# A change to a kernel

A Trainium2 kernel in raw Bass. Each change is traced through the code before it is run; then its result is given, and at the end why.

## The inputs

From the reference program:

~~~python
kernel_name = 'mk_prb_d1_jaxref_r4_f7dfc9'
_drawn_inputs = setup_inputs
def setup_inputs(seed: int=0):
    np.random.seed(seed)
    _w = jnp.asarray
    def _L0_attn_setup():
        import jax, jax.numpy as jnp
        import numpy as np
        B, S, D, H = (2, 512, 512, 16)
        HD = D // H
        def _alibi_slopes(num_heads):
            ratio = 2.0 ** (-8.0 / num_heads)
            return ratio ** jnp.arange(1, num_heads + 1, dtype=jnp.float32)
        key = jax.random.key(seed)
        ks = jax.random.split(key, 9)
        sd = 1.0 / np.sqrt(D)
        inp = {'x': jax.random.normal(ks[0], (B, S, D), dtype=jnp.float32)}
        for i, name in enumerate(['Wq', 'Wk', 'Wv', 'Wo']):
            inp[name] = jax.random.normal(ks[1 + i], (D, D), dtype=jnp.float32) * sd
        for i, name in enumerate(['bq', 'bk', 'bv', 'bo']):
            inp[name] = jax.random.normal(ks[5 + i], (D,), dtype=jnp.float32) * 0.02
        return inp
    _L0_attn_in = _L0_attn_setup()
    def _L0_ffn_setup():
        import jax, jax.numpy as jnp
        import numpy as np
        E = 8
        TOP_K = 2
        D = 512
        F_E = 2048 // E
        EPS = 1e-06
        SCALE = E / TOP_K
        key = jax.random.key(seed)
        ks = jax.random.split(key, 6)
        B, S = (2, 512)
        std = 0.02
        return {'hidden_states': jax.random.normal(ks[0], (B, S, D), jnp.float32), 'router_w': jax.random.normal(ks[1], (E, D), jnp.float32) * std, 'norm_w': jnp.ones((D,), jnp.float32), 'gate_w': jax.random.normal(ks[2], (E, D, F_E), jnp.float32) * std, 'up_w': jax.random.normal(ks[3], (E, D, F_E), jnp.float32) * std, 'down_w': jax.random.normal(ks[4], (E, F_E, D), jnp.float32) * std}
    _L0_ffn_in = _L0_ffn_setup()
    _d = {'L0_attn_x': _L0_attn_in['x'], 'L0_attn_Wq': _L0_attn_in['Wq'], 'L0_attn_bq': _L0_attn_in['bq'], 'L0_attn_Wk': _L0_attn_in['Wk'], 'L0_attn_bk': _L0_attn_in['bk'], 'L0_attn_Wv': _L0_attn_in['Wv'], 'L0_attn_bv': _L0_attn_in['bv'], 'L0_attn_Wo': _L0_attn_in['Wo'], 'L0_attn_bo': _L0_attn_in['bo'], 'L0_ffn_router_w': _L0_ffn_in['router_w'], 'L0_ffn_norm_w': _L0_ffn_in['norm_w'], 'L0_ffn_gate_w': _L0_ffn_in['gate_w'], 'L0_ffn_up_w': _L0_ffn_in['up_w'], 'L0_ffn_down_w': _L0_ffn_in['down_w']}
    _x0 = _d['L0_attn_x']
    _d['L0_attn_x'] = jax.random.normal(jax.random.fold_in(jax.random.key(seed), 1), (2, 2048, 512), dtype=_x0.dtype)
    del _x0
    return _d
def setup_inputs(seed=0):
    import zlib
    import numpy as np
    out = dict(_drawn_inputs(seed))
    spreads = {'L0_ffn_norm_w': (1.0, 0.2)}
    factors = {'L0_attn_bq': 8.0, 'L0_attn_bk': 8.0, 'L0_attn_bv': 3.213, 'L0_attn_bo': 3.144}
    for name, (base, spread) in spreads.items():
        noise = np.random.default_rng([zlib.crc32(name.encode()), seed]).standard_normal(out[name].shape)
        drawn = base * np.exp(spread * noise) if base else spread * noise
        out[name] = jnp.asarray(drawn.astype(out[name].dtype))
    for name, factor in factors.items():
        out[name] = (out[name] * factor).astype(out[name].dtype)
    return out
~~~

## The kernel

This version passes the check below. Parts that the changes do not touch are left out, as marked.

~~~python
from contextlib import ExitStack
import concourse.bass as bass
from concourse import mybir
F32 = mybir.dt.float32
F32R = mybir.dt.float32r
BF16 = mybir.dt.bfloat16
I32 = mybir.dt.int32
U32 = mybir.dt.uint32
ACT = mybir.ActivationFunctionType
ALU = mybir.AluOpType
AX = mybir.AxisListType
P = 128
B, S, D, H = 2, 2048, 512, 16
HD = D // H
E, TOP_K = 8, 2
F = 2048 // E
T = B * S
TT = T // P
# ... lines 19 to 21 left out
CH = 512
# ... lines 23 to 27 left out
NMT = (TOP_K * T + E * (P - 1)) // P
LN_EPS, RMS_EPS = 1e-5, 1e-6
MOE_SCALE = E / TOP_K
SCALE = float(HD) ** -0.5
NEG = -float(2 ** 100)
# ... lines 33 to 81 left out
assert LOOPS * HEADS_RING == NH - 2
def low_count(h, u):
    return NSPLIT * h + sum(SPLIT[:u + 1])
VS = 3 * HD
STEPS_PER_PAIR = 34
class Links:
    def __init__(self, eng, sem):
        self.eng, self.sem, self.base, self.n = eng, sem, 0, 0
    def __call__(self, ins):
        self.n += 1
        ins.then_inc(self.sem, 1)
        self.eng.wait_ge(self.sem, self.base + self.n)
def attention_and_experts(nc, x, Wq, bq, Wk, bk, Wv, bv, Wo, bo, rwT, nw, gate_w, up_w, down_w,
                          cst, rows, alibi, spread, token_pairs, no_pairs, no_rows, out):
    with ExitStack() as top:
        def dram(name, shape, dt):
            return nc.dram_tensor(name, shape, dt).ap()
        q_hi_d, q_lo_d = dram("q_hi_d", [B, D, S], F32), dram("q_lo_d", [B, D, S], F32)
        k_hi_d, k_lo_d = dram("k_hi_d", [B, D, S], F32), dram("k_lo_d", [B, D, S], F32)
        ctx_d = dram("ctx_d", [B * D, S], F32)
        weight_sums_d = dram("weight_sums_d", [NH, S], F32)
        inverse_d = dram("inverse_d", [2, NH, S], F32)
        bias_d = dram("bias_d", [H, 2, S], F32)
        xn_d = dram("xn_d", [T + P, D], F32)
        list_d = dram("list_d", [NMT * P, 2], I32)
        v_d = dram("v_d", [B, H, P, QT * VS], F32)
        def sb(ctx, name, shape, dt):
            return ctx.enter_context(nc.sbuf_tensor(name, shape, dt))
        def ps(ctx, name, shape, dt=F32):
            return ctx.enter_context(nc.psum_tensor(name, shape, dt))
        def sem(ctx, name):
            return ctx.enter_context(nc.semaphore(name))
        consts = sb(top, "consts", [P, 5, P], F32)
        ident, triu, ones = consts[:, 0, :], consts[:, 3, :], consts[:, 4, :]
        mask_r = sb(top, "mask_r", [P, 3, P], BF16)
        ident_r, mask_m, mask_s = mask_r[:, 0, :], mask_r[:, 1, :], mask_r[:, 2, :]
        rows_c = sb(top, "rows_c", [P, E + NMT + 1], F32)
        top_val = sb(top, "top_val", [P, TT, 8], F32)
# ... lines 120 to 125 stand in the diff
            lists = sb(late, "lists", [P, NMT, 2], I32)
            w_hi = sb(late, "gu_hi", [P, E, KD, 2 * F], F32R)
            w_lo = sb(late, "gu_lo", [P, E, KD, 2 * F], F32R)
            output(nc, sb, ps, sem, locals())
            experts(nc, sb, ps, sem, locals())
def project(nc, sb, ps, sem, t):
    x = t["x"]
    consts, mask_r, ident = t["consts"], t["mask_r"], t["ident"]
    top_val, top_idx = t["top_val"], t["top_idx"]
    NJ = 2 * G + TPC
    BANKS = 4
    QK_RING = 4
    with ExitStack() as ctx:
        w_raw = sb(ctx, "w_raw", [P, KD, D], F32)
        w_hi = sb(ctx, "w_hi", [P, 3, KD, D], F32R)
        w_lo = sb(ctx, "w_lo", [P, 3, KD, D], F32R)
        rw_raw = sb(ctx, "rw_raw", [P, KD, E], F32)
        nw_col = sb(ctx, "nw_col", [P, KD], F32)
        rw = sb(ctx, "rw", [P, KD, 2 * E], F32R)
        b_col = sb(ctx, "b_col", [P, 2, G], F32)
        bv_row = sb(ctx, "bv_row", [P, D], F32)
        al_raw = sb(ctx, "al_raw", [H, CH], F32)
        al = sb(ctx, "al", [H, 2, CH], F32R)
        xs = sb(ctx, "xs", [P, 2, TPC, D], F32)
        x_hi = sb(ctx, "x_hi", [P, 2, KD, CH], F32R)
        x_lo = sb(ctx, "x_lo", [P, 2, KD, CH], F32R)
        qk_hi = sb(ctx, "qk_hi", [P, QK_RING, CH], F32R)
        qk_lo = sb(ctx, "qk_lo", [P, QK_RING, CH], F32R)
        v_raw = sb(ctx, "v_raw", [P, TPC, D], F32)
        v_rows = sb(ctx, "v_rows", [P, 2, H, TPC, VS], F32R)
        squares = sb(ctx, "squares", [P, D], F32)
        stats = sb(ctx, "stats", [P, TPC, 6], F32)
        mv = sb(ctx, "mv", [P, TPC, 2], F32)
        ve = sb(ctx, "ve", [P, TPC], F32)
        sd = sb(ctx, "sd", [P, TPC], F32)
        rstd = sb(ctx, "rstd", [P, TPC], F32)
        newton = sb(ctx, "newton", [P, TPC], F32)
        ssq = sb(ctx, "ssq", [P, TPC], F32)
# ... lines 164 to 207 left out
        def x_rows(c):
            return x[bass.ds(c * CH, CH), :].rearrange("(j p) d -> p j d", p=P)
        @block.sync
        def _(sp):
# ... lines 212 to 235 left out
            def chunk(c, par, load):
                sp.wait_ge(xn_ready, TPC * (c + 1))
                sp.dma_start(t["xn_d"][bass.ds(c * CH, CH), :].rearrange("(j p) d -> p j d", p=P),
                             xs[:, par]).then_inc(xn_stored[par], 16)
                for g in range(2 * G):
# ... lines 241 to 243 left out
                    cols = bass.ds((c % (NCH // B)) * CH, CH)
                    for d, s in ((hi_d, qk_hi), (lo_d, qk_lo)):
                        dst = d[bass.ds(c // (NCH // B), 1), rows, cols].rearrange("a r n -> (a r) n")
# ... lines 247 to 253 left out
                dst = t["v_d"][bass.ds(c // (NCH // B), 1), :, :, bass.ds((c % (NCH // B)) * TPC * VS, TPC * VS)]
                sp.dma_start(dst.rearrange("a h p n -> p (a h) n"),
                             v_rows[:, par].rearrange("p h j n -> p h (j n)").bitcast(F32)).then_inc(v_stored[par], 16)
            with nc.sync.Fori(0, NCH // 2 - 1) as i:
# ... lines 258 to 269 left out
        def _(pool):
            for a in range(S // CH):
# ... lines 272 to 276 left out
                nc.gpsimd.tensor_tensor(al[:, 1], al_raw[:, :], al[:, 0].bitcast(F32), ALU.subtract).then_inc(al_ready, 1)
# ... lines 278 to 280 left out
            def v_low(c, par, j):
                pool.wait_ge(v_high_ready, TPC * c + j + 1)
                nc.gpsimd.tensor_tensor(v_rows[:, par, :, j, 2 * HD:VS], v_raw[:, j].rearrange("p (h w) -> p h w", h=H),
                                        v_rows[:, par, :, j, 0:HD].bitcast(F32), ALU.subtract).then_inc(v_low_ready, 1)
            pool.sem_inc(v_low_ready, TPC)
            with nc.gpsimd.Fori(0, NCH // 2) as i:
# ... lines 287 to 290 left out
        def _(act):
# ... lines 292 to 347 left out
            with nc.scalar.Fori(0, NCH // 2 - 1) as i:
# ... lines 349 to 353 left out
        def _(dve):
            step = Links(dve, dve_step)
            def inverse_root(out, var, root):
                step(nc.vector.reciprocal(out, root))
                step(nc.vector.tensor_tensor(newton[:, :], out, out, ALU.mult))
                step(nc.vector.tensor_tensor(newton[:, :], newton[:, :], var, ALU.mult))
                step(nc.vector.tensor_scalar(newton[:, :], newton[:, :], -0.5, 1.5, ALU.mult, ALU.add))
                step(nc.vector.tensor_tensor(out, out, newton[:, :], ALU.mult))
            def norm_stats(c, par):
# ... lines 363 to 370 left out
                nc.vector.tensor_scalar(ve[:, :], mv[:, :, 1], LN_EPS, None, ALU.add).then_inc(ve_ready, 1)
            def normalise(c, par):
                dve.wait_ge(sd_ready, c + 1)
                inverse_root(rstd[:, :], ve[:, :], sd[:, :])
                for j in range(TPC):
                    nc.vector.tensor_scalar(xs[:, par, j], xs[:, par, j], mv[:, j, 0:1], rstd[:, j:j + 1],
                                            ALU.subtract, ALU.mult).then_inc(xn_ready, 1)
            def mean_square(c):
                dve.wait_ge(ssq_ready, 1 + TPC * (c + 1))
                nc.vector.tensor_scalar(ms[:, :], ssq[:, :], 1.0 / D, RMS_EPS, ALU.mult, ALU.add).then_inc(ms_ready, 1)
# ... lines 381 to 383 left out
            def w_low(w):
                dve.wait_ge(w_hi_done, w + 1)
                nc.vector.tensor_tensor(w_lo[:, w], w_raw[:, :, :], w_hi[:, w].bitcast(F32),
                                        ALU.subtract).then_inc(w_split, 1)
            def x_low(c, par, k):
                dve.wait_ge(xh_ready, KD * c + k + 1)
                nc.vector.tensor_tensor(x_lo[:, par, k], xt[:, k % 2], x_hi[:, par, k].bitcast(F32),
                                        ALU.subtract).then_inc(xl_ready, 1)
            def qk_low(c, g):
                dve.wait_ge(qk_hi_ready, 2 * G * c + g + 1)
                nc.vector.scalar_tensor_tensor(qk_lo[:, g % QK_RING], pj[:, g % BANKS], b_col[:, g // G, g % G:g % G + 1],
                                               qk_hi[:, g % QK_RING].bitcast(F32), ALU.add,
                                               ALU.subtract).then_inc(pj_used, 1)
            def keep_values(c, j):
                dve.wait_ge(pj_ready, NJ * c + 2 * G + j + 1)
                dve.wait_ge(v_low_ready, TPC * c + j + 1)
                nc.vector.tensor_tensor(v_raw[:, j], pj[:, j % BANKS], bv_row[:, :], ALU.add).then_inc(pj_used, 1)
            def route(c, par):
# ... lines 402 to 404 left out
                step(nc.vector.tensor_tensor(logits[:, :, :], halves[:, :, 0:E], halves[:, :, E:2 * E], ALU.add))
                step(nc.vector.tensor_tensor(logits[:, :, :], logits[:, :, :],
                                             rms[:, par].unsqueeze(2).to_broadcast([P, TPC, E]), ALU.mult))
# ... lines 408 to 415 left out
                nc.vector.tensor_copy(top_val[:, bass.ds(TPC * c, TPC), :], best[:, :, :])
                step(nc.vector.tensor_copy(top_idx[:, bass.ds(TPC * c, TPC), :], best_at[:, :, :]))
# ... lines 418 to 425 left out
            for k in range(KD):
                last = nc.vector.tensor_scalar(rw_raw[:, k], rw_raw[:, k], nw_col[:, k:k + 1], None, ALU.mult)
            step(last)
            step(nc.vector.tensor_copy(rw[:, :, 0:E], rw_raw[:, :, :]))
            nc.vector.tensor_tensor(rw[:, :, E:2 * E], rw_raw[:, :, :], rw[:, :, 0:E].bitcast(F32),
                                    ALU.subtract).then_inc(rw_ready, 1)
# ... lines 432 to 454 left out
            with nc.vector.Fori(0, NCH // 2 - 1) as i:
# ... lines 456 to 463 left out
        def _(pe):
            def transpose_x(c, par, k):
                pe.wait_ge(xn_ready, TPC * (c + 1))
                pe.wait_ge(xl_ready, KD * c + k + 1)
                for j in range(TPC):
                    last = nc.tensor.transpose(xt[:, k % 2, j * P:(j + 1) * P], xs[:, par, j, k * P:(k + 1) * P], ident)
# ... lines 470 to 503 left out
                        pe.wait_ge(w_split, 2)
                    if ahead and g >= G:
                        transpose_x(c + 1, 1 - par, g - G)
                    qk_tile(c, par, g)
                pe.wait_ge(w_split, 3)
                for j in range(TPC):
                    v_tile(c, par, j)
                router_tiles(c, par)
            with nc.tensor.Fori(0, NCH // 2 - 1) as i:
                chunk(2 * i, 0, True)
                chunk(2 * i + 1, 1, True)
            chunk(NCH - 2, 0, True)
            chunk(NCH - 1, 1, False)
def attend(nc, sb, ps, sem, t):
    ident, ident_r, mask_m, mask_s = t["ident"], t["ident_r"], t["mask_m"], t["mask_s"]
    with ExitStack() as ctx:
        k_st = sb(ctx, "k_st", [P, HEADS_RING, S], F32R)
        q_st = sb(ctx, "q_st", [P, HEADS_RING, S], F32R)
        v_split = sb(ctx, "v_split", [P, HEADS_RING, QT, VS], F32R)
        probs = sb(ctx, "probs", [P, P_RING, CH], F32)
        probs_hi = sb(ctx, "probs_hi", [P, P_RING, CH], F32R)
        probs_lo = sb(ctx, "probs_lo", [P, P_RING, CH], F32R)
        high_sums = sb(ctx, "high_sums", [2 * HD, 2, CH], F32)
        m_part = sb(ctx, "m_part", [P, M_PARTS, QT], F32)
        m_max = sb(ctx, "m_max", [P, QT], F32)
        m_rows = sb(ctx, "m_rows", [QT, 2, P], F32R)
        idx_f = sb(ctx, "idx_f", [P, TT, TOP_K], F32)
        hot = sb(ctx, "hot", [P, TOP_K, TT, E], F32)
        both = sb(ctx, "both", [P, TT, E], F32)
        counts = sb(ctx, "counts", [P, 2, TT, E], F32)
        so_far = sb(ctx, "so_far", [P, TT, E], F32)
        padded_i = sb(ctx, "padded_i", [P, E], I32)
        padded = sb(ctx, "padded", [P, E], F32)
        ends = sb(ctx, "ends", [P, E], F32)
        starts = sb(ctx, "starts", [P, E], F32)
        base = sb(ctx, "base", [P, TT, E], F32)
        slot_f = sb(ctx, "slot_f", [P, TT, TOP_K], F32)
        slot_tile_i = sb(ctx, "slot_tile_i", [P, TT, TOP_K], I32)
# ... lines 542 to 547 stand in the diff
        pairs = sb(ctx, "pairs", [P, TT, TOP_K, 2], I32)
        m_ps = ps(ctx, "m_ps", [P, M_BUFS, M_WIDE])
        s_ps = ps(ctx, "s_ps", [P, S_BUFS, CH])
        o_ps = ps(ctx, "o_ps", [P, 2, CH])
        k_ones = sem(ctx, "k_ones")
        q_ones = sem(ctx, "q_ones")
        q_more_ones = sem(ctx, "q_more_ones")
        st_loaded = [sem(ctx, f"st_loaded{p}") for p in range(HEADS_RING)]
        s_ready = sem(ctx, "s_ready")
        p_ready = sem(ctx, "p_ready")
        pv_done = sem(ctx, "pv_done")
        m_scored = sem(ctx, "m_scored")
        m_taken = sem(ctx, "m_taken")
        m_rows_ready = sem(ctx, "m_rows_ready")
        m_placed = sem(ctx, "m_placed")
        lo_ready = sem(ctx, "lo_ready")
        o_copied = sem(ctx, "o_copied")
        o_added = sem(ctx, "o_added")
        ctx_stored = [sem(ctx, f"ctx_stored{p}") for p in range(2)]
        counts_taken = sem(ctx, "counts_taken")
        hot_ready = sem(ctx, "hot_ready")
        counted = sem(ctx, "counted")
        gap_ready = sem(ctx, "gap_ready")
        ratio_ready = sem(ctx, "ratio_ready")
        ids_loaded = sem(ctx, "ids_loaded")
        slots_ready = sem(ctx, "slots_ready")
        listed = sem(ctx, "listed")
        dve_step = sem(ctx, "dve_step2")
        ST_DMAS = 8
        QCS = S // CH
        block = ctx.enter_context(nc.Block())
        def low_operands(u):
            w = s_span(u)[1]
            return (probs_lo[:, u % P_RING, 0:w], probs[:, u % P_RING, 0:w], probs_hi[:, u % P_RING, 0:w].bitcast(F32))
        def transposed(d, n):
            return d[bass.ds(n // H, 1), bass.ds((n % H) * HD, HD), :].rearrange("a r n -> (a r) n")
        @block.sync
        def _(sp):
            sp.dma_start(pairs[:, :, :, :].rearrange("p a k c -> p (a k c)"), t["token_pairs"]).then_inc(ids_loaded, 16)
            def load(n, r, first=False):
                k_hi, k_lo = transposed(t["k_hi_d"], n), transposed(t["k_lo_d"], n)
                q_hi, q_lo = transposed(t["q_hi_d"], n), transposed(t["q_lo_d"], n)
                bias = t["bias_d"][bass.ds(n % H, 1), :, :].rearrange("a r n -> (a r) n")
                for dst, at, src in ((k_st, 0, k_hi), (q_st, 0, q_hi), (k_st, 32, k_hi), (q_st, 32, q_lo),
                                     (k_st, 64, k_lo), (q_st, 64, q_hi)):
                    sp.dma_start(dst[at:at + HD, r, :].bitcast(F32), src).then_inc(st_loaded[r], 16)
                sp.dma_start(v_split[:, r].rearrange("p t w -> p (t w)").bitcast(F32),
                             t["v_d"][bass.ds(n // H, 1), bass.ds(n % H, 1), :, :].rearrange("a h p n -> (a h p) n")
                             ).then_inc(st_loaded[r], 16)
                if first:
# ... lines 598 to 604 left out
            def store_context(n, qc):
                sp.wait_ge(o_added, 2 + QCS * n + qc + 1)
                at = slice(qc * CH, (qc + 1) * CH)
                sp.dma_start(t["ctx_d"][bass.ds(n * HD, HD), at], high_sums[0:HD, qc % 2, :]).then_inc(ctx_stored[qc % 2], 16)
                sp.dma_start(t["weight_sums_d"][bass.ds(n, 1), at], high_sums[HD:HD + 1, qc % 2, :]).then_inc(ctx_stored[qc % 2], 16)
            load(0, 0, first=True)
            load(1, 1, first=True)
# ... lines 612 to 626 left out
            with nc.sync.Fori(0, LOOPS) as i:
# ... lines 628 to 638 left out
        def _(pool):
# ... lines 640 to 645 left out
            def low_part(n, u):
                pool.wait_ge(p_ready, S_BUFS + NS * n + u + 1)
                nc.gpsimd.tensor_tensor(*low_operands(u), ALU.subtract).then_inc(lo_ready, 1)
            def list_tokens(tiles):
                for a in tiles:
                    for k in range(TOP_K):
                        nc.gpsimd.indirect_dma_start(
                            out=t["list_d"], out_offset=bass.IndirectOffsetOnAxis(ap=t["slot"][:, a, k:k + 1], axis=0),
                            in_=pairs[:, a, k, :], in_offset=None).then_inc(listed, 16)
# ... lines 655 to 664 left out
            first = TT // 2 + 3
            list_tokens(range(0, 5))
            step_n(0, tiles=range(5, first), before=False)
            with nc.gpsimd.Fori(0, LOOPS) as i:
                for k in range(1, HEADS_RING + 1):
                    step_n(HEADS_RING * i + k)
            step_n(NH - 1, tiles=range(first, TT))
# ... lines 672 to 676 left out
        def _(act):
# ... lines 678 to 683 left out
            def weights(n, u):
# ... lines 685 to 688 left out
                if SPLIT[u]:
                    nc.scalar.activation(probs_hi[:, u % P_RING, 0:w], scores, ACT.Exp, scale=SCALE)
                nc.scalar.activation(probs[:, u % P_RING, 0:w], scores, ACT.Exp, scale=SCALE).then_inc(p_ready, 1)
# ... lines 692 to 702 left out
            with nc.scalar.Fori(1, NH) as n:
# ... lines 704 to 706 left out
        def _(dve):
# ... lines 708 to 717 left out
            def maxima_rows(n, placed_before):
# ... lines 719 to 723 left out
                V.tensor_tensor(m_rows[:, 1], src, m_rows[:, 0].bitcast(F32), ALU.subtract).then_inc(m_rows_ready, 1)
            def add_sums(n, qc):
                dve.wait_ge(o_copied, QCS * n + qc + 1)
                high = high_sums[0:HD, qc % 2, :]
                V.tensor_tensor(high, o_ps[2 * HD:VS, qc % 2, :], high, ALU.add).then_inc(o_added, 1)
            def place_tokens():
                numbers, firsts = t["rows_c"][:, 0:E], t["rows_c"][0:1, E:]
                top_val = t["top_val"]
                share = pairs[:, :, :, 1].bitcast(F32)
                V.tensor_tensor(gap[:, :], top_val[:, :, 1], top_val[:, :, 0], ALU.subtract).then_inc(gap_ready, 1)
# ... lines 734 to 736 left out
                                           numbers.unsqueeze(1).to_broadcast([P, TT, E]), ALU.is_equal)
                step(last)
                V.tensor_tensor(both[:, :, :], hot[:, 0], hot[:, 1], ALU.add).then_inc(hot_ready, 1)
                dve.wait_ge(ratio_ready, 1)
                dve.wait_ge(ids_loaded, 16)
                step(V.tensor_scalar(denom[:, :], ratio[:, :], 1.0, None, ALU.add))
                step(V.reciprocal(denom[:, :], denom[:, :]))
                step(V.tensor_scalar(share[:, :, 0], denom[:, :], MOE_SCALE, None, ALU.mult))
                step(V.tensor_tensor(share[:, :, 1], share[:, :, 0], ratio[:, :], ALU.mult))
                dve.wait_ge(counted, 1)
                step(V.tensor_copy(counts[:, :, :, :], o_ps[:, 1, :].rearrange("p (a t e) -> p a t e", a=2, t=TT)))
                dve.sem_inc(counts_taken, 1)
                for e in range(E):
                    last = V.tensor_tensor_scan(so_far[:, :, e], t["ones"][:, 0:TT], counts[:, 1, :, e], 0.0,
                                                ALU.mult, ALU.add)
                step(last)
                step(V.tensor_scalar(padded_i[:, :], so_far[:, TT - 1, :], float(P - 1), None, ALU.add))
                shift = P.bit_length() - 1
                step(V.tensor_scalar(padded_i[:, :], padded_i[:, :], shift, shift, ALU.logical_shift_right,
                                     ALU.logical_shift_left))
                step(V.tensor_copy(padded[:, :], padded_i[:, :]))
                step(V.tensor_tensor_scan(ends[:, :], t["ones"][:, 0:E], padded[:, :], 0.0, ALU.mult, ALU.add))
                step(V.tensor_tensor(starts[:, :], ends[:, :], padded[:, :], ALU.subtract))
                step(V.tensor_tensor(base[:, :, :], so_far[:, :, :], counts[:, 1], ALU.subtract))
                step(V.tensor_tensor(base[:, :, :], base[:, :, :], counts[:, 0], ALU.add))
                step(V.tensor_tensor(base[:, :, :], base[:, :, :], starts[:, :].unsqueeze(1).to_broadcast([P, TT, E]), ALU.add))
                for k in range(TOP_K):
                    last = V.tensor_tensor(hot[:, k], hot[:, k], base[:, :, :], ALU.mult)
                step(last)
                for k in range(TOP_K):
                    last = V.tensor_reduce(slot_f[:, :, k], hot[:, k], AX.X, ALU.add)
                step(last)
                step(V.tensor_copy(slot_tile_i[:, :, :], slot_f[:, :, :]))
                step(V.tensor_scalar(slot_tile_i[:, :, :], slot_tile_i[:, :, :], shift, None, ALU.logical_shift_right))
                step(V.tensor_copy(slot_tile[:, :, :], slot_tile_i[:, :, :]))
                step(V.tensor_scalar(slot_f[:, :, :], slot_f[:, :, :], float(NMT), None, ALU.mult))
                step(V.tensor_scalar(slot_tile[:, :, :], slot_tile[:, :, :], float(P * NMT - 1), None, ALU.mult))
                V.tensor_tensor(t["slot"][:, :, :], slot_f[:, :, :], slot_tile[:, :, :], ALU.subtract).then_inc(slots_ready, 1)
                step(V.tensor_tensor(passed[:, :, :], firsts.unsqueeze(2).to_broadcast([1, NMT + 1, E]),
# ... lines 776 to 781 stand in the diff
            for m in range(NM):
                take_maximum(0, m)
            fold_maxima(0)
            maxima_rows(0, False)
            def step_n(n, maxima=True, before=True):
                for kind, u, back in ATTEND:
                    if back and not before:
                        continue
                    if kind == "O":
                        add_sums(n - back, u)
                    if maxima and kind == "M":
                        take_maximum(n + 1, u)
                    if maxima and kind == "X":
                        fold_maxima(n + 1)
                    if maxima and kind == "W":
                        maxima_rows(n + 1, True)
            step_n(0, before=False)
            start = step.n
            per = 1
            with nc.vector.Fori(0, LOOPS) as i:
                for k in range(1, HEADS_RING + 1):
                    n = HEADS_RING * i + k
                    step.base, step.n = start + (n - 1) * per, 0
                    step_n(n)
                    assert step.n == per, step.n
            step_n(NH - 1, maxima=False)
            add_sums(NH - 1, QCS - 1)
        @block.tensor
        def _(pe):
            def maximum_tile(n, r, m, first=False):
                qt, part = M_UNITS[m]
                k0, w = m_span(m)
                if m >= M_BUFS:
                    pe.wait_ge(m_taken, M_SLOTS * n + m - M_BUFS + 1)
                elif not first:
                    pe.wait_ge(m_rows_ready, n)
                for c0 in range(0, w, CH):
                    cw = min(CH, w - c0)
                    diagonal = k0 + c0 + cw == (qt + 1) * P
# ... lines 821 to 826 left out
            def transpose_maxima(n):
                pe.wait_ge(m_taken, M_SLOTS * (n + 1))
                nc.tensor.transpose(m_ps[0:QT, NM % M_BUFS, 0:P], m_max[:, :], ident).then_inc(m_scored, 1)
# ... lines 830 to 840 left out
            def value_products(n, r, u):
# ... lines 842 to 845 left out
                at = slice(q0 - qc * CH, CH)
                place = u % P_RING
                if SPLIT[u]:
                    pe.wait_ge(lo_ready, low_count(n, u))
                    nc.tensor.matmul(o_ps[0:VS, qc % 2, at], v_split[:, r, kt, :], probs_hi[:, place, 0:w],
                                     start=(kt == 0), stop=True, skip_group_check=True)
                    last = nc.tensor.matmul(o_ps[0:VS, qc % 2, at], v_split[:, r, kt, :], probs_lo[:, place, 0:w],
                                            start=False, stop=True, skip_group_check=True)
                else:
                    pe.wait_ge(p_ready, S_BUFS + NS * n + u + 1)
                    last = nc.tensor.matmul(o_ps[0:VS, qc % 2, at], v_split[:, r, kt, :].bitcast(F32), probs[:, place, 0:w],
# ... lines 857 to 865 left out
            for m in range(NM):
                maximum_tile(0, 0, m, first=True)
# ... lines 868 to 888 left out
            with nc.tensor.Fori(0, LOOPS) as i:
# ... lines 890 to 895 left out
def output(nc, sb, ps, sem, t):
# ... lines 897 to 903 left out
    with ExitStack() as ctx:
# ... lines 905 to 946 left out
        def _(sp):
            rows_of = lambda d: d.rearrange("n (a b) -> (n a) b", b=NH * S // P)
            def columns(u):
                return u // (NU // B), bass.ds((u % (NU // B)) * UW, UW)
            def load_sums(u, par):
                b, at = columns(u)
                sp.dma_start(sums[:, par], t["ctx_d"][bass.ds(b * D, D), at].rearrange("(g p) n -> p g n", p=P)).then_inc(sums_loaded[par], 16)
            def load_inverses(u, par):
                b, at = columns(u)
                for part in range(2):
                    sp.dma_start(inv_st[part * H:(part + 1) * H, par, :].bitcast(F32),
                                 t["inverse_d"][part, bass.ds(b * H, H), at]).then_inc(inv_loaded[par], 16)
            def x_rows(d, u):
                return d[bass.ds(u * UW, UW), :].rearrange("(j p) d -> p j d", p=P)
            def load_x(u, r):
                sp.dma_start(xb[:, r], x_rows(t["x"], u)).then_inc(x_loaded[r], 16)
            def load_weights(e, half):
                for part, name in enumerate(("gate_w", "up_w")):
                    src = t[name][bass.ds(e, 1), half * KH * P:(half + 1) * KH * P, :]
# ... lines 966 to 986 left out
            sp.dma_start(t["lists"][:, :, :].rearrange("p n c -> p (n c)"),
# ... lines 988 to 1002 left out
            with nc.sync.Fori(0, NU // X_RING - 1) as i:
# ... lines 1004 to 1011 left out
        def _(pool):
            pool.wait_ge(small_loaded, 32)
            def add_bias(u, r):
                pool.wait_ge(x_loaded[r], 16 * (u // X_RING + 1))
                for j in range(TPU):
                    nc.gpsimd.tensor_tensor(xb[:, r, j], xb[:, r, j], bo_row[:, :], ALU.add).then_inc(xb_ready, 1)
            def place(w, e, r):
                half = r % 2
                return w[:, bass.ds(e, 1), half * KH:(half + 1) * KH, :].rearrange("p a k f -> p (a k) f")
            with nc.gpsimd.Fori(0, NU // X_RING) as i:
                for r in range(X_RING):
# ... lines 1023 to 1025 left out
                    nc.gpsimd.tensor_tensor(place(w_lo, e, r), w_raw[:, r % 2], place(w_hi, e, r).bitcast(F32),
                                            ALU.subtract).then_inc(w_lo_ready, 1)
        @block.scalar
        def _(act):
# ... lines 1030 to 1038 left out
            with nc.scalar.Fori(0, NU // X_RING) as i:
                for r in range(X_RING):
# ... lines 1041 to 1043 left out
                    dst = w_hi[:, bass.ds(e, 1), half * KH:(half + 1) * KH, :].rearrange("p a k f -> p (a k) f")
                    nc.scalar.activation(dst, w_raw[:, half], ACT.Copy).then_inc(w_hi_ready, 1)
        @block.vector
        def _(dve):
# ... lines 1048 to 1054 left out
            V.tensor_tensor(inv_lo, inv, inv_hi.bitcast(F32), ALU.subtract).then_inc(inv_ready, 1)
# ... lines 1056 to 1058 left out
            V.tensor_tensor(wo_lo[:, :, :], wo_raw, wo_hi[:, :, :].bitcast(F32), ALU.subtract).then_inc(wo_ready, 1)
            def context(u, r):
                dve.wait_ge(sums_loaded[r % 2], 16 * (u // 2 + 1))
                dve.wait_ge(inv_spread, u + 1)
                V.tensor_tensor(sums[:, r % 2], sums[:, r % 2], inv_ps[:, r % 2], ALU.mult).then_inc(ctx_ready, 1)
                dve.wait_ge(hi_ready, u + 1)
                V.tensor_tensor(ctx_lo[:, r % 2], sums[:, r % 2], ctx_hi[:, r % 2].bitcast(F32), ALU.subtract).then_inc(lo_ready, 1)
            def take(u, r):
                dve.wait_ge(projected, 2 + u + 1)
                dve.wait_ge(xb_ready, TPU * (u + 1))
                for j in range(TPU):
                    V.tensor_tensor(xb[:, r, j], out_ps[:, r % 2, j], xb[:, r, j], ALU.add).then_inc(taken, 1)
            def unit(u, r, ahead=True):
                if ahead:
                    context(u + 1, r + 1)
                take(u, r)
            context(0, 0)
            with nc.vector.Fori(0, NU // X_RING - 1) as i:
                for r in range(X_RING):
                    unit(X_RING * i + r, r)
            for r in range(X_RING):
                unit(NU - X_RING + r, r, ahead=r < X_RING - 1)
        @block.tensor
        def _(pe):
            def spread_inverses(u, r, first=False):
                pe.wait_ge(inv_loaded[r % 2], 32 * (u // 2 + 1))
                if not first:
                    pe.wait_ge(ctx_ready, u - 1)
                for g in range(G):
                    last = nc.tensor.matmul(inv_ps[:, r % 2, g], spread[:, g * P:(g + 1) * P], inv_st[:, r % 2, :],
                                            start=True, stop=True)
                last.then_inc(inv_spread, 1)
            def project_unit(u, r):
                pe.wait_ge(lo_ready, u + 1)
                pe.wait_ge(taken, TPU * (u + 1))
                for j in range(TPU):
                    rows = slice(j * P, (j + 1) * P)
                    for g in range(G):
                        for n, (lhs, w) in enumerate(((ctx_hi, wo_hi), (ctx_hi, wo_lo), (ctx_lo, wo_hi))):
                            last = nc.tensor.matmul(out_ps[:, r % 2, j], lhs[:, r % 2, g, rows], w[:, g, :],
                                                    start=(g == 0 and n == 0), stop=(g == G - 1 and n == 2))
                last.then_inc(projected, 1)
            pe.wait_ge(spread_ready, 1)
            for u in range(2):
                spread_inverses(u, u, first=True)
            pe.wait_ge(wo_ready, 1)
            with nc.tensor.Fori(0, NU // X_RING - 1) as i:
                for r in range(X_RING):
                    project_unit(X_RING * i + r, r)
                    spread_inverses(X_RING * i + r + 2, r)
            for r in range(X_RING):
                project_unit(NU - X_RING + r, r)
# ... lines 1111 to 1122 stand in the diff
        x_lo = sb(ctx, "ex_lo", [P, 2, KD, P], F32R)
        th = sb(ctx, "th", [P, 2, F], F32)
        gated = sb(ctx, "gated", [P, 2, F], F32)
        inner = sb(ctx, "inner", [P, 2, F], F32)
        inner_t = sb(ctx, "inner_t", [P, 2, KF, P], F32)
        y = sb(ctx, "y", [P, 2, D], F32)
        xt_ps = ps(ctx, "xt_ps", [P, 2, KD, P])
        h_ps = ps(ctx, "h_ps", [P, 2, 2 * F])
        it_ps = ps(ctx, "it_ps", [P, 2, CH])
        y_ps = ps(ctx, "y_ps", [P, 2, D])
        w_down_loaded = sem(ctx, "w_down_loaded")
        held = sem(ctx, "held")
        row_in_ready = sem(ctx, "row_in_ready")
        share_ready = sem(ctx, "share_ready")
        xg_loaded = [sem(ctx, f"xg_loaded{p}") for p in range(2)]
        x_turned = sem(ctx, "x_turned")
        x_hi_ready = sem(ctx, "ex_hi_ready")
        x_lo_ready = sem(ctx, "ex_lo_ready")
        h_ready = sem(ctx, "h_ready")
        th_ready = sem(ctx, "th_ready")
        gated_ready = sem(ctx, "gated_ready")
        inner_ready = sem(ctx, "inner_ready")
        inner_turned = sem(ctx, "inner_turned")
# ... lines 1146 to 1164 stand in the diff
        def _(pool):
            def hold():
                pool.sem_inc(held, 1)
            def fetch(n, p):
                pool.wait_ge(x_turned, n + 1)
                hold()
                nc.gpsimd.tensor_copy(row_in[:, p:p + 1], lists[:, bass.ds(n, 1), 0]).then_inc(row_in_ready, 1)
                pool.wait_ge(row_in_ready, n + 1)
                hold()
# ... lines 1174 to 1207 stand in the diff
                act.wait_ge(x_turned, 2 + n + 1)
                act.wait_ge(h_ready, n + 1)
                nc.scalar.activation(x_hi[:, p], xt_ps[:, p], ACT.Copy).then_inc(x_hi_ready, 1)
            def half_tanh(n, p):
# ... lines 1212 to 1232 stand in the diff
            def low(n, p):
                dve.wait_ge(x_hi_ready, n + 1)
                V.tensor_tensor(x_lo[:, p], xt_ps[:, p], x_hi[:, p].bitcast(F32), ALU.subtract).then_inc(x_lo_ready, 1)
            def gate(n, p):
                dve.wait_ge(th_ready, n + 1)
                V.scalar_tensor_tensor(gated[:, p], th[:, p], 1.0, h_ps[:, p, 0:F], ALU.add, ALU.mult).then_inc(gated_ready, 1)
                dve.wait_ge(gated_ready, n + 1)
                dve.wait_ge(inner_turned, n + 1)
                V.scalar_tensor_tensor(inner[:, p], gated[:, p], 0.5, h_ps[:, p, F:2 * F], ALU.mult, ALU.mult).then_inc(inner_ready, 1)
            def take_turned(n, p):
                dve.wait_ge(inner_turned, 2 + n + 1)
                dve.wait_ge(y_made, n + 1)
                V.tensor_copy(inner_t[:, p], it_ps[:, p, 0:F].rearrange("p (k n) -> p k n", k=KF)).then_inc(inner_t_ready, 1)
            for s in (x_lo_ready, inner_ready, inner_t_ready):
                dve.sem_inc(s, 2)
            low(0, 0)
            low(1, 1)
            gate(0, 0)
            def step(n, p, left):
                take_turned(n, p)
                if left > 1:
                    gate(n + 1, 1 - p)
                if left > 2:
                    low(n + 2, p)
            over_tiles(nc.vector, step)
        @block.tensor
        def _(pe):
            def expert_of(n):
                return pe.value_load(tile_expert[0:1, bass.ds(n, 1)], min_val=0, max_val=E - 1)
            def turn_rows(n, p):
                pe.wait_ge(xg_loaded[p], 16 * (n // 2 + 1))
                pe.wait_ge(x_lo_ready, n + 1)
                for k in range(KD):
                    last = nc.tensor.transpose(xt_ps[:, p, k], xg[:, p, k * P:(k + 1) * P], ident)
                last.then_inc(x_turned, 1)
            def gate_up(n, p):
                e = expert_of(n)
                pe.wait_ge(x_lo_ready, 2 + n + 1)
                pe.wait_ge(inner_ready, n + 1)
                for k in range(KD):
                    for m, (lhs, w) in enumerate(((x_hi, w_hi), (x_hi, w_lo), (x_lo, w_hi))):
                        rhs = w[:, bass.ds(e, 1), k, :].rearrange("p a f -> p (a f)")
# ... lines 1275 to 1277 left out
            def turn_inner(n, p):
                pe.wait_ge(inner_ready, 2 + n + 1)
                pe.wait_ge(inner_t_ready, n + 1)
                for k in range(KF):
                    last = nc.tensor.transpose(it_ps[:, p, k * P:(k + 1) * P], inner[:, p, k * P:(k + 1) * P], ident)
                last.then_inc(inner_turned, 1)
            def down(n, p):
# ... lines 1285 to 1288 left out
                for k in range(KF):
                    rhs = w_down[:, bass.ds(e, 1), k, :].rearrange("p a n -> p (a n)")
# ... lines 1291 to 1297 left out
            def step(n, p, left):
                if left > 1:
                    gate_up(n + 1, 1 - p)
                turn_inner(n, p)
                if left > 2:
                    turn_rows(n + 2, p)
                down(n, p)
            over_tiles(nc.tensor, step)
def kernel(**inputs):
# ... lines 1307 to 1314 left out
    arrays = {
# ... lines 1316 to 1320 left out
        "cst": np.concatenate([i == j, np.where(j <= i, 0.0, NEG), np.where(j >= i, 0.0, NEG), i < j,
                               np.ones((P, P))], axis=1).astype(f32),
        "rows": np.tile(np.concatenate([np.arange(E), P * np.arange(NMT + 1)]).astype(f32), (P, 1)),
        "alibi": ((2.0 ** (-8.0 / H)) ** np.arange(1, H + 1)[:, None] * np.arange(1 - S, 1)[None, :] / SCALE).astype(f32),
        "spread": np.tile(np.arange(H)[:, None] == np.arange(D)[None, :] // HD, (2, 1)).astype(f32),
        "token_pairs": np.stack([np.repeat(i + P * np.arange(TT)[None, :], TOP_K, axis=1),
                                 np.zeros((P, TT * TOP_K))], axis=-1).reshape(P, -1).astype(np.int32),
        "no_pairs": np.stack([T + np.arange(NMT * P) // NMT, np.zeros(NMT * P)], axis=-1).reshape(P, -1).astype(np.int32),
# ... lines 1329 to 1337 left out
~~~

## The check

Each version is built for the chip and then run in the instruction-level simulator with its race detector on. The run must end, and the outputs must be finite and agree with the reference within bounds. A version can fail by a data race, a semaphore race, a deadlock, NaN or inf, wrong values, a read of memory that it has not written, or a refusal by the build. The simulator fills memory that was never written with NaN and refuses most reads of bytes that still belong to an earlier tile.

## Change 1, to the kernel above

~~~diff
--- before.py
+++ after.py
@@ -120,6 +120,7 @@
         top_idx = sb(top, "top_idx", [P, TT, 8], U32)
         slot = sb(top, "slot", [P, TT, TOP_K], U32)
         tile_expert = sb(top, "tile_expert", [1, NMT + 1], I32)
+        add_after = sb(top, "add_after", [1, NMT + 1], I32)
         project(nc, sb, ps, sem, locals())
         attend(nc, sb, ps, sem, locals())
         with ExitStack() as late:
@@ -542,6 +543,8 @@
         slot_tile = idx_f
         passed = sb(ctx, "passed", [1, NMT + 1, E], F32)
         te_f = sb(ctx, "te_f", [1, NMT + 1], F32)
+        opens = sb(ctx, "opens", [1, NMT + 1], F32)
+        past = sb(ctx, "past", [1, NMT + 1], F32)
         gap = sb(ctx, "gap", [P, TT], F32)
         ratio = sb(ctx, "ratio", [P, TT], F32)
         denom = sb(ctx, "denom", [P, TT], F32)
@@ -776,6 +779,17 @@
                                      ends[0:1, :].unsqueeze(1).to_broadcast([1, NMT + 1, E]), ALU.is_ge))
                 step(V.tensor_reduce(te_f[:, :], passed[:, :, :], AX.X, ALU.add))
                 V.tensor_scalar(t["tile_expert"][:, :], te_f[:, :], float(E - 1), None, ALU.min)
+                after = t["add_after"]
+                V.memset(opens[:, 0:1], 1.0)
+                V.tensor_tensor(opens[:, 1:], te_f[:, 1:], te_f[:, 0:NMT], ALU.not_equal)
+                V.tensor_scalar(past[:, :], te_f[:, :], float(E), None, ALU.is_ge)
+                step(V.tensor_scalar(after[:, :], firsts, float(P), 0.0, ALU.subtract, ALU.max))
+                step(V.tensor_tensor(opens[:, :], opens[:, :], past[:, :], ALU.max))
+                step(V.tensor_scalar(after[:, :], after[:, :], 8, 4, ALU.logical_shift_right, ALU.logical_shift_left))
+                step(V.tensor_copy(past[:, :], after[:, :]))
+                step(V.tensor_scalar(opens[:, :], opens[:, :], 16.0, None, ALU.mult))
+                step(V.tensor_tensor(opens[:, :], opens[:, :], past[:, :], ALU.add))
+                V.tensor_copy(after[:, :], opens[:, :])
             V.memset(q_st[ROW_BIAS:P, 0, :].bitcast(F32), 1.0).then_inc(q_ones, 1)
             place_tokens()
             step(V.memset(m_part[:, :, :], NEG))
@@ -1111,12 +1125,12 @@
                 if r < X_RING - 2:
                     spread_inverses(NU - X_RING + r + 2, r)
 def experts(nc, sb, ps, sem, t):
-    ident, tile_expert, lists = t["ident"], t["tile_expert"], t["lists"]
+    ident, tile_expert, add_after, lists = t["ident"], t["tile_expert"], t["add_after"], t["lists"]
     w_hi, w_lo, out = t["w_hi"], t["w_lo"], t["out"]
     with ExitStack() as ctx:
         w_down = sb(ctx, "w_down", [P, E, KF, D], F32)
         row_in = sb(ctx, "row_in", [P, 2], I32)
-        row_out = sb(ctx, "row_out", [P, 2], I32)
+        row_out = sb(ctx, "row_out", [P, 4], I32)
         share = sb(ctx, "share", [P, 2], F32)
         xg = sb(ctx, "xg", [P, 2, D], F32)
         x_hi = sb(ctx, "ex_hi", [P, 2, KD, P], F32R)
@@ -1146,19 +1160,17 @@
         inner_t_ready = sem(ctx, "inner_t_ready")
         y_made = sem(ctx, "y_made")
         y_scaled = sem(ctx, "y_scaled")
-        added = sem(ctx, "added")
+        added = [sem(ctx, f"added{p}") for p in range(2)]
         block = ctx.enter_context(nc.Block())
-        def over_tiles(engine, step):
+        def over_tiles(engine, step, at=0):
             loops = (NMT - 3) // 2
-            with engine.Fori(0, loops) as i:
+            with engine.Fori(at, loops) as i:
                 for p in range(2):
                     step(2 * i + p, p, NMT)
             for tile in range(2 * loops, NMT):
                 step(tile, tile % 2, NMT - tile)
         @block.sync
         def _(sp):
-            for p in range(2):
-                sp.wait_ge(xg_loaded[p], 16)
             for e in range(E):
                 sp.dma_start(w_down[:, e], t["down_w"][e].rearrange("(k p) n -> p k n", p=P)).then_inc(w_down_loaded, 16)
         @block.gpsimd
@@ -1174,34 +1186,44 @@
                 nc.gpsimd.indirect_dma_start(out=xg[:, p, :], out_offset=None, in_=t["xn_d"],
                                              in_offset=bass.IndirectOffsetOnAxis(ap=row_in[:, p:p + 1], axis=0)
                                              ).then_inc(xg_loaded[p], 16)
-            def take_shares(n, p):
-                nc.gpsimd.tensor_copy(row_out[:, p:p + 1], lists[:, bass.ds(n, 1), 0])
+            def take_shares(n, r):
+                p = r % 2
+                nc.gpsimd.tensor_copy(row_out[:, r:r + 1], lists[:, bass.ds(n, 1), 0])
                 nc.gpsimd.tensor_copy(share[:, p:p + 1], lists[:, bass.ds(n, 1), 1].bitcast(F32)).then_inc(share_ready, 1)
-            def add_rows(n, p):
+            def add_rows(n, r, first):
+                p = r % 2
                 pool.wait_ge(share_ready, n + 1)
+                if not first:
+                    after = pool.value_load(add_after[0:1, bass.ds(n, 1)], min_val=16, max_val=16 * (NMT // 2 + 1))
+                    pool.wait_ge(added[1 - p], after)
+                elif n:
+                    pool.wait_ge(added[1 - p], 16)
                 pool.wait_ge(y_scaled, 2 + n + 1)
                 hold()
-                nc.gpsimd.indirect_dma_start(out=out, out_offset=bass.IndirectOffsetOnAxis(ap=row_out[:, p:p + 1], axis=0),
-                                             in_=y[:, p, :], in_offset=None, compute_op=ALU.add).then_inc(added, 16)
+                nc.gpsimd.indirect_dma_start(out=out, out_offset=bass.IndirectOffsetOnAxis(ap=row_out[:, r:r + 1], axis=0),
+                                             in_=y[:, p, :], in_offset=None, compute_op=ALU.add).then_inc(added[p], 16)
             pool.sem_inc(x_turned, 2)
             for n in range(2):
                 fetch(n, n)
             take_shares(0, 0)
             for n in range(2, 4):
                 fetch(n, n % 2)
-            def step(n, p, left):
-                add_rows(n, p)
+            def step(n, r, left, first=False):
+                add_rows(n, r, first)
                 if left > 4:
-                    fetch(n + 4, p)
+                    fetch(n + 4, r % 2)
                 if left > 1:
-                    take_shares(n + 1, 1 - p)
-                pool.wait_ge(added, 16 * (n + 1))
-            loops = (NMT - 4) // 2
-            with nc.gpsimd.Fori(0, loops) as i:
-                for p in range(2):
-                    step(2 * i + p, p, NMT)
-            for n in range(2 * loops, NMT):
-                step(n, n % 2, NMT - n)
+                    take_shares(n + 1, (r + 1) % 4)
+            loops = (NMT - 4) // 4
+            for n in range(4):
+                step(n, n, NMT, first=n < 3)
+            with nc.gpsimd.Fori(1, loops) as i:
+                for r in range(4):
+                    step(4 * i + r, r, NMT)
+            for n in range(4 * loops, NMT):
+                step(n, n % 4, NMT - n)
+            for p in range(2):
+                pool.wait_ge(added[p], 16 * len(range(p, NMT, 2)))
         @block.scalar
         def _(act):
             def high(n, p):
@@ -1212,21 +1234,25 @@
                 act.wait_ge(h_ready, 2 + n + 1)
                 act.wait_ge(inner_ready, n + 1)
                 nc.scalar.activation(th[:, p], h_ps[:, p, 0:F], ACT.Tanh, scale=0.5).then_inc(th_ready, 1)
-            def scale(n, p):
+            def scale(n, p, first):
                 act.wait_ge(y_made, 2 + n + 1)
                 act.wait_ge(share_ready, n + 1)
+                if not first:
+                    act.wait_ge(added[p], 16 * (n // 2))
                 nc.scalar.activation(y[:, p], y_ps[:, p], ACT.Copy, scale=share[:, p:p + 1]).then_inc(y_scaled, 1)
             act.sem_inc(y_scaled, 2)
             high(0, 0)
             high(1, 1)
             half_tanh(0, 0)
-            def step(n, p, left):
+            def step(n, p, left, first=False):
                 if left > 1:
                     half_tanh(n + 1, 1 - p)
                 if left > 2:
                     high(n + 2, p)
-                scale(n, p)
-            over_tiles(nc.scalar, step)
+                scale(n, p, first)
+            for n in range(2):
+                step(n, n, NMT, first=True)
+            over_tiles(nc.scalar, step, at=1)
         @block.vector
         def _(dve):
             V = nc.vector
~~~

### Trace

1. The diff, hunk by hunk.
   - Top level: new `add_after` [1, NMT+1] I32.
   - `attend`: new `opens` and `past`, [1, NMT+1] F32.
   - `place_tokens`: eleven new VectorE instructions filling `add_after` from `te_f` and `firsts`.
   - `experts` head: unpacks `add_after`; `row_out` grows from 2 to 4 columns.
   - `added` becomes two semaphores by parity; `over_tiles` gains `at`; SP loses its two `xg_loaded` waits ahead of the `w_down` loads.
   - Pool: `add_rows` waits on the other parity at a loaded value, the step's wait on `added` goes, the loop is unrolled by four, and final waits are added.
   - ScalarE: `scale` waits on `added[p]`; tiles 0 and 1 are peeled.

2. Trip counts. NMT = (2·4096 + 8·127)//128 = 9208//128 = 71.
   - ScalarE peels tiles 0 and 1, then `Fori(1, 34)` covers 2..67, and the tail covers 68..70.
   - Pool peels 0..3, `loops` = 67//4 = 16, `Fori(1, 16)` covers 4..63, and the tail covers 64..70 with `left` 7..1. `fetch(n + 4)` last runs at n=66 for tile 70; `take_shares(n + 1)` last runs at n=69.
   - Each tile occurs once on each engine. Closed.

3. Values in `add_after`. `firsts` is 128m.
   - `after` = max(128m − 128, 0), then >>8 <<4, which is 16·floor((m−1)/2). `opens` then adds 16 where it is 1.
   - m=3: 16, or 32 if opening. m=4: 16 or 32. m=5: 32 or 48. m=70: 544 or 560.
   - The bounds are `min_val=16` and `max_val=16 * (NMT // 2 + 1)` = 576. Only m=3..70 are loaded, so every value lies inside. All numbers are small integers, exact in fp32.

4. Are the new VectorE instructions ordered among themselves? `te_f` is finished by the `step` on its reduce.
   - The memset writes `opens[:, 0:1]` and the compare writes `opens[:, 1:]`, 71 elements from `te_f[:, 1:]` and `te_f[:, 0:NMT]`; these outputs are disjoint. `past` follows, then `step` on `after`.
   - That semaphore sits on the fourth instruction. The Trainium skill's PSUM page states a strict FIFO queue, and its VectorE page that the next op, where it is held, does not start until the pipe empties, with a semaphore or an intervening op needed for visibility. The wait on the fourth therefore covers the three before it.
   - Next come max into `opens` (stepped), shift on `after` (stepped), copy to `past` (stepped after its reader), multiply, and add, each stepped. The last copy into `after` is read only in a later Block.
   - `step.n` grows by six, but `start = step.n` is taken after `place_tokens()`, so the loop bases move with it. Closed.

5. Operand legality. All tensors are on partition 0 in SBUF, so two-input ops start in one quadrant. `after` is I32 for the shifts, and its fp32 computation is converted on write. `firsts` is [1, 72], matching `after`. The value load reads one I32 word of `add_after`, whose bytes all come from the full-width copy above. Whether `wait_ge` takes a loaded register cannot be read here directly; Fori expressions are already given to it, and `value_load` results already serve in `bass.ds`. This is a small residual doubt.

6. Space. Growth is 288 bytes at top level, 576 in `attend`, and 8 in `experts`. The `attend` total needs ring sizes that are left out, so no sum is formed.

7. Can two adds in flight hit the same row of `out`? The Trainium skill's DMA page warns that an accumulate loses a write to the same bytes landing between its read and write, so order is needed wherever rows repeat.
   - Add n against n−2: `scale(n)` waits `added[p] >= 16 * (n // 2)`, and Pool waits `y_scaled >= 2 + n + 1`. At n=4 that is `added[0]>=32`, tiles 0 and 2. At n=70 it is 560, the 35 even tiles 0..68.
   - Add n against n−3: n=4 waits `added[1]>=16`, tile 1; n=5 waits `added[0]>=32`, tiles 0 and 2; n=3 waits `added[0]>=16`, tile 0.
   - Add n against n−1: ordered when opening (n=4: 32, tiles 1 and 3). Otherwise both may be in flight, and both tiles then belong to the same expert.

8. Can same-expert tiles share a row? A token's two choices are different experts, so it occurs once per expert. Padding names row T + partition in every column of `no_pairs`, so two padded tiles would collide. Within one expert only its last tile has padding, so its predecessor is full. Trailing tiles with `te_f` ≥ 8 are all padding and share rows, but `past` forces `opens` to 1 there. An expert change is caught by `not_equal`, including a skip over an empty expert. The overlapping pairs therefore have disjoint 2 KiB rows. If a checker charged an indirect write to its whole tensor, `list_tokens` would already be unordered: its loop issues scatters to `list_d` with no wait between.

9. First tiles. n=0 waits on neither; n=1 waits `added[0]>=16`; n=2 waits `added[1]>=16`, while `scale(2)` waits `added[0]>=16`. All fully ordered.

10. Semaphore ambiguity: may two DMAs in flight share one `added[p]`? Add n+2 needs `y_scaled` for n+2, hence `scale(n+2)`, hence add n complete at 16 per add. One is in flight per semaphore, so a multiple of 16 means complete adds in order, as the DMA page requires.

11. Reuse of `row_out`. At step n, `take_shares(n + 1, (r + 1) % 4)` overwrites the slot of tile n−3. Step 3 writes slot 0 after waiting for tile 0; step 4 writes slot 1 after tile 1; step 69 writes the slot of tile 66 after `added[0]>=544`, the 34 even tiles 0..66. The closing line is `pool.wait_ge(added[1 - p], after)`.

12. Reuse of `share` and `y`. `share[1-p]` is rewritten for n+1 after Pool has seen `y_scaled` for n, hence `scale(n-1)` done. `y[:, p]` is rewritten by `scale(n)` after add n−2 completes through the new wait; tiles 0 and 1 have no predecessor.

13. Removed SP waits. `w_down` may now load as the block starts. Does it overwrite bytes that `output` still uses? Compute on them ends with that Block. Final stores in `output` are in left-out lines, but Pool's printed waits here include none on an `output` semaphore before adding to `out`; the passing version's adds could therefore only be ordered after those stores by `output` itself. PE keeps its own waits on `xg_loaded`.

14. Deadlock. Pool step n needs `scale(n)`, which needs add n−2, issued two Pool steps earlier, and `down(n)`. PE's `turn_rows(n + 2)` needs the fetch from Pool step n−2. `fetch(n + 4)` needs `turn_rows(n + 2)`, which PE runs before `down(n)`. No cycle. The final Pool waits are 16·36 and 16·35, matching 36 even and 35 odd tiles.

15. Weighing. No fault was found. The riskiest new access is the pair of accumulates n−1 and n in flight together on `out`. It is closed by the `opens` computation with `V.tensor_tensor(opens[:, :], opens[:, :], past[:, :], ALU.max)`, which leaves overlap only between same-expert tiles with distinct rows. The remaining doubts are how the checker treats concurrent indirect accumulates and the register-held wait. The forecast is a pass.

Verdict before the run: it passes the check (chance of passing: 83 in 100).

### Result

The version passed the check.

## Why change 1 passed

A near version failed with a data race:

~~~text
RaceCondition: Single-core race (core 0)
WRITE(row_out) without proper synchronization with prior op READ(row_out) that updates added0 to 32, but this WRITE only waited on added0 >= 16.
Prior Instruction I-8189 :  PL DMACopy out=[dt.float32@out_set:[[512, 4224], [1, 512]]] in=[dt.float32@y_set:[[1024, 128], [1, 512]], dt.int32@row_out_set:[[2, 128], [1, 1]], R[Pool_last_index_8187]] queue=qPoolDynamic mode=Copy oob_is_err=True cce_op=AluOpType.add single_packet=False ant_dge_precooked=False  update:S[added0]+=16
Current Instruction I-8224 :  PL TensorCopy out=[dt.int32@row_out_set:[[2, 128], [1, 1]]] in=[dt.int32@lists_set+8:[[142, 128], [2, 1]]] 
~~~

From that version to this one:

~~~diff
--- before.py
+++ after.py
@@ -1131,5 +1131,5 @@
         w_down = sb(ctx, "w_down", [P, E, KF, D], F32)
         row_in = sb(ctx, "row_in", [P, 2], I32)
-        row_out = sb(ctx, "row_out", [P, 2], I32)
+        row_out = sb(ctx, "row_out", [P, 4], I32)
         share = sb(ctx, "share", [P, 2], F32)
         xg = sb(ctx, "xg", [P, 2, D], F32)
@@ -1187,8 +1187,10 @@
                                              in_offset=bass.IndirectOffsetOnAxis(ap=row_in[:, p:p + 1], axis=0)
                                              ).then_inc(xg_loaded[p], 16)
-            def take_shares(n, p):
-                nc.gpsimd.tensor_copy(row_out[:, p:p + 1], lists[:, bass.ds(n, 1), 0])
+            def take_shares(n, r):
+                p = r % 2
+                nc.gpsimd.tensor_copy(row_out[:, r:r + 1], lists[:, bass.ds(n, 1), 0])
                 nc.gpsimd.tensor_copy(share[:, p:p + 1], lists[:, bass.ds(n, 1), 1].bitcast(F32)).then_inc(share_ready, 1)
-            def add_rows(n, p, first):
+            def add_rows(n, r, first):
+                p = r % 2
                 pool.wait_ge(share_ready, n + 1)
                 if not first:
@@ -1199,5 +1201,5 @@
                 pool.wait_ge(y_scaled, 2 + n + 1)
                 hold()
-                nc.gpsimd.indirect_dma_start(out=out, out_offset=bass.IndirectOffsetOnAxis(ap=row_out[:, p:p + 1], axis=0),
+                nc.gpsimd.indirect_dma_start(out=out, out_offset=bass.IndirectOffsetOnAxis(ap=row_out[:, r:r + 1], axis=0),
                                              in_=y[:, p, :], in_offset=None, compute_op=ALU.add).then_inc(added[p], 16)
             pool.sem_inc(x_turned, 2)
@@ -1207,18 +1209,18 @@
             for n in range(2, 4):
                 fetch(n, n % 2)
-            def step(n, p, left, first=False):
-                add_rows(n, p, first)
+            def step(n, r, left, first=False):
+                add_rows(n, r, first)
                 if left > 4:
-                    fetch(n + 4, p)
+                    fetch(n + 4, r % 2)
                 if left > 1:
-                    take_shares(n + 1, 1 - p)
-            loops = (NMT - 4) // 2
+                    take_shares(n + 1, (r + 1) % 4)
+            loops = (NMT - 4) // 4
             for n in range(4):
-                step(n, n % 2, NMT, first=n < 3)
-            with nc.gpsimd.Fori(2, loops) as i:
-                for p in range(2):
-                    step(2 * i + p, p, NMT)
-            for n in range(2 * loops, NMT):
-                step(n, n % 2, NMT - n)
+                step(n, n, NMT, first=n < 3)
+            with nc.gpsimd.Fori(1, loops) as i:
+                for r in range(4):
+                    step(4 * i + r, r, NMT)
+            for n in range(4 * loops, NMT):
+                step(n, n % 4, NMT - n)
             for p in range(2):
                 pool.wait_ge(added[p], 16 * len(range(p, NMT, 2)))
~~~

The easiest place to break was the reuse of `row_out`, whose columns the accumulating DMA reads as indices while in flight.

The change drops the old `pool.wait_ge(added, 16 * (n + 1))` at the end of each Pool step. Of the two `added` semaphores, `add_rows(n)` now waits only on the other parity's, from n=3 at a loaded value. For m=4 in the middle of an expert that value is 16·floor(3/2) = 16, so tile 1 is known complete and tile 3 may still be in flight.

With two columns, `take_shares(n + 1, 1 - p)` rewrites the column that add n−1 is reading. The near version's message shows this: the prior read of `row_out` "updates added0 to 32" (tile 2), while the write "only waited on added0 >= 16". That is step 3, which waits `added[0]` ≥ 16 and then loads tile 4's rows into tile 2's column: the write reads `lists_set+8`, which at two I32 per tile is tile 4, and it goes to column 0.

With `row_out` [P, 4] and `(r + 1) % 4`, step n overwrites tile n−3's column, and `pool.wait_ge(added[1 - p], after)` covers n−3: step 3 overwrites tile 0's, covered by 16.

The rule comes from the message: a DMA's index read lasts until its semaphore. The skill's DMA page likewise makes the completion semaphore the ordering.

The trace in hindsight. The forecast was right. Step 11 decided it: slot of tile n−3, closed by the wait on `added[1 - p]`. Its numbers recount: 544 = 16·34 for even tiles 0..66.

One number is false. Step 1 counts eleven new VectorE instructions in `place_tokens`; the diff adds ten. The slip does not touch the argument. Step 2's ranges for Pool and ScalarE recount. Step 4's "`step.n` grows by six" is true: six `step` calls are added.

Step 5's doubt about a register-held wait is settled by the pass. Step 7's concurrent accumulates pass the checker; disjointness on a chip rests on step 8's argument, not on the run. Steps 6 and 13 rested on left-out lines.

To carry over. When a wait for an accumulating indirect DMA is loosened so that two stay in flight, check the index buffer as well as the data: its slot may be rewritten only after a wait or an explicit drain that covers that slot's own earlier DMA.
